# A change to a kernel

A Trainium2 kernel in Tile. Each change is traced through the code before it is run; then its result is given, and at the end why.

## The inputs

From the reference program:

~~~python
kernel_name = 'mk_xattn_ffn_d1_seqx_r4_750c02'
~~~

The reference program's inputs, by name, type and shape:

~~~text
x: float32 [16, 128, 512]
ctx_2048: float32 [16, 128, 512]
L0_xattn_w_in: float32 [384, 128]
L0_xattn_b_in: float32 [384]
L0_xattn_w_out: float32 [128, 128]
L0_xattn_b_out: float32 [128]
L0_xattn_w_ct: float32 [128, 128]
L0_xattn_b_ct: float32 [128]
L0_ffn_Wr: float32 [16, 512]
L0_ffn_bias: float32 [16]
L0_ffn_Wg: float32 [16, 512, 256]
L0_ffn_Wu: float32 [16, 512, 256]
L0_ffn_Wd: float32 [16, 256, 512]
L0_ffn_sWg: float32 [512, 256]
L0_ffn_sWu: float32 [512, 256]
L0_ffn_sWd: float32 [256, 512]
~~~

## The kernel

This version passes the check below. Parts that the changes do not touch are left out, as marked.

~~~python
import heapq
import itertools
from contextlib import ExitStack
import concourse.bass as bass
import concourse.tile as tile
from concourse import mybir
from concourse.masks import make_identity
from concourse._compat import with_exitstack
F32 = mybir.dt.float32
F32R = mybir.dt.float32r
BF16 = mybir.dt.bfloat16
I32 = mybir.dt.int32
AF = mybir.ActivationFunctionType
ALU = mybir.AluOpType
AX = mybir.AxisListType
PSUM = bass.MemoryType.PSUM
P = 128
BAND = 64
HEADS = 8
TOPK = 2
MASK = -1e30
LN_EPS = 1e-5
W_EPS = 1e-9
FL_B3 = 0
FL_Y = 0
FL_XR = 0
FL_MASK = ()
CAPACITY = (512, 448, 416, 384, 352, 320, 320, 288, 272, 256, 256, 256, 224, 208, 192, 160)
@with_exitstack
def xattn_moe_kernel(
    ctx: ExitStack,
    tc: tile.TileContext,
    x: bass.AP,
    enc: bass.AP,
    w_inT: bass.AP,
    b_in: bass.AP,
# ... lines 37 to 49 left out
):
    nc = tc.nc
    V = nc.vector
    N, E, T = x.shape
    assert E == P and T == 4 * P
    D = E // HEADS
    B = BAND
    NB = T // B
    NP = HEADS // 2
    SCALE = 1.0 / D**0.5
    NX, H, I = Wg.shape
    HC, IC = H // P, I // P
    GR = 4
    NG = N // GR
    ROWS = N * P
    WX = H + 4
    CAPS = CAPACITY
    NT = [-(-c // P) for c in CAPS]
    NTM = max(NT)
    FAR = float(1 << 20)
    parts = [(0, 0), (0, 1), (0, 2), (1, 0), (1, 1), (2, 0)]
    NS = len(parts) * D
    NK = P - 2
    const = ctx.enter_context(tc.tile_pool(name="const", bufs=1))
    f2 = ctx.enter_context(tc.tile_pool(name="f2", bufs=2))
    yp = ctx.enter_context(tc.tile_pool(name="yp", bufs=3))
    fp = ctx.enter_context(tc.tile_pool(name="fp", bufs=1))
    raws = ctx.enter_context(tc.tile_pool(name="raw", bufs=4))
    wa = ctx.enter_context(tc.tile_pool(name="wa", bufs=1))
    xq = ctx.enter_context(tc.tile_pool(name="xq", bufs=1))
    early = ctx.enter_context(ExitStack())
    sk = early.enter_context(tc.tile_pool(name="sk", bufs=1))
    ap = early.enter_context(tc.tile_pool(name="ap", bufs=4))
    xp = early.enter_context(tc.tile_pool(name="xp", bufs=5))
    dr = ctx.enter_context(tc.tile_pool(name="dr", bufs=1, space=bass.MemoryType.DRAM))
    dr2 = ctx.enter_context(tc.tile_pool(name="dr2", bufs=2, space=bass.MemoryType.DRAM))
    xrows = dr.tile([ROWS, WX], F32, tag="xrows", name="xrows")
    def f32(t):
        return t.bitcast(F32)
    acc = {}
    live = {}
    def late(start, wanted=True, at=("stacks", 1)):
        if wanted and at in live:
            with tc.issue_after(live[at]):
                return start()
        return start()
    def load_x(n):
        acc[n] = xp.tile([P, T], F32, tag="x", name=f"x{n}")
        late(lambda: nc.sync.dma_start(acc[n], x[n]), n > 2, ("stacks", 0 if n == 3 else 1))
    wi = const.tile([P, 3 * E], F32, tag="wi", name="wi")
    wo = const.tile([P, E], F32, tag="wo", name="wo")
    wc = const.tile([P, E], F32, tag="wc", name="wc")
    wr = const.tile([P, HC, NX], F32, tag="wr", name="wr")
    bin_ = const.tile([P, 3], F32, tag="bin", name="bin")
    bo = const.tile([P, 1], F32, tag="bo", name="bo")
    bc = const.tile([P, 1], F32, tag="bc", name="bc")
    rb = const.tile([P, NX], F32, tag="rb", name="rb")
    load_x(0)
    nc.scalar.dma_start(wi, w_inT)
    nc.scalar.dma_start(bin_, b_in.rearrange("(k p) -> p k", p=P))
    load_x(1)
# ... lines 111 to 114 left out
    ):
        nc.sync.dma_start(dst, src)
    mhalf = const.tile([P, N], F32, tag="mhalf", name="mhalf")
    nc.gpsimd.memset(mhalf, -0.5)
    ident = const.tile([P, P], F32, tag="ident", name="ident")
    make_identity(nc, ident)
    identb = const.tile([P, P], BF16, tag="identb", name="identb")
    V.tensor_copy(identb, ident)
    keep = const.tile([P, 2, B], BF16, tag="keep", name="keep")
# ... lines 124 to 134 left out
    hide = const.tile([P, 2, B], BF16, tag="hide", name="hide")
    V.tensor_scalar(hide, keep, -1.0, -MASK, ALU.add, ALU.mult)
    hide3 = const.tile([P, 3 * B], BF16, tag="hide3", name="hide3")
# ... lines 138 to 140 left out
    onesb = const.tile([P, 2 * D], F32, tag="onesb", name="onesb")
    V.memset(onesb, 0.0)
    for g in range(2):
        V.memset(onesb[B * g : B * (g + 1), D * g : D * (g + 1)], 1.0)
    wr2 = const.tile([P, HC, 2 * NX], F32R, tag="wr2", name="wr2")
    rank = const.tile([P, NX], F32, tag="rank", name="rank")
    iota = const.tile([P, NX], F32, tag="iota", name="iota")
    upper = const.tile([P, P], BF16, tag="upper", name="upper")
    ones = const.tile([P, P], BF16, tag="ones", name="ones")
    numi = const.tile([P, P], I32, tag="numi", name="numi")
    nums = const.tile([P, P], F32, tag="nums", name="nums")
    pidi = const.tile([P, 1], I32, tag="pidi", name="pidi")
    pid = const.tile([P, 1], F32, tag="pid", name="pid")
    tok = const.tile([P, N], F32, tag="tok", name="tok")
    tile1 = const.tile([P, TOPK, N], F32, tag="tile1", name="tile1")
    jp = const.tile([P, NTM], F32, tag="jp", name="jp")
    trash = const.tile([P, NTM], F32, tag="trash", name="trash")
    stack = const.tile([2 * NX, NX], F32, tag="stack", name="stack")
    nc.gpsimd.memset(ones, 1.0)
    def constants():
        with tc.issue_after(live[True, 0]):
            nc.gpsimd.iota(numi, pattern=[[1, P]], base=0, channel_multiplier=0)
            nc.gpsimd.iota(pidi, pattern=[[0, 1]], base=0, channel_multiplier=1)
            for n in range(N):
                nc.gpsimd.memset(tile1[:, :, n : n + 1], float(n + 1))
        nc.gpsimd.memset(upper, 1.0)
        nc.gpsimd.affine_select(
            out=upper, in_=upper, compare_op=ALU.is_gt, fill=0.0,
            base=0, pattern=[[1, P]], channel_multiplier=-1,
        )
        V.tensor_copy(nums, numi)
        V.tensor_copy(pid, pidi)
        V.tensor_copy(iota, nums[:, 0:NX])
        V.tensor_scalar(rank, iota, -1.0, float(NX), ALU.mult, ALU.add)
        for n in range(N):
            V.tensor_scalar(tok[:, n : n + 1], pid, float(P * n), None, ALU.add)
        for j in range(NTM):
            V.tensor_scalar(jp[:, j : j + 1], pid, float(P * j), None, ALU.add)
        V.tensor_scalar(trash, jp, float(ROWS), None, ALU.add)
        make_identity(nc, stack[0:NX, :])
        nc.sync.dma_start(stack[NX : 2 * NX, :], stack[0:NX, :])
        V.tensor_copy(wr2[:, :, 0:NX], wr)
        V.tensor_tensor(wr2[:, :, NX:], wr, f32(wr2[:, :, 0:NX]), ALU.subtract)
        yield 1.0
    cnt = const.tile([P, NX], F32, tag="cnt", name="cnt")
    hot0 = const.tile([P, NX], F32, tag="hot0", name="hot0")
    e0 = const.tile([P, 1], F32, tag="e0", name="e0")
    e0i = const.tile([P, 1], I32, tag="e0i", name="e0i")
    mv1 = const.tile([P, N, 2], F32, tag="mv1", name="mv1")
    mv2 = const.tile([P, N, 2], F32, tag="mv2", name="mv2")
    rs1 = const.tile([P, N], F32, tag="rs1", name="rs1")
    rs2 = const.tile([P, N], F32, tag="rs2", name="rs2")
    def stats(src, mv, rs, n):
        s6 = f2.tile([P, 6], F32, tag="st", name="st")
        V.bn_stats(s6, src)
        V.bn_aggr(mv[:, n, :], s6)
        yield 0.7
        one = slice(n, n + 1)
        nc.gpsimd.tensor_scalar(rs[:, one], mv[:, n, 1:2], LN_EPS, None, ALU.add)
        last = nc.gpsimd.tensor_tensor(rs[:, one], rs[:, one], mhalf[:, 0:1], ALU.pow)
        live[rs is rs1, n] = last.ins
    def normalise(dst, src, mv, rs, n, act=False):
        if act:
            nb = f2.tile([P, 1], F32, tag="nb", name="nb")
            V.scalar_tensor_tensor(nb, mv[:, n, 0:1], -1.0, rs[:, n : n + 1], ALU.mult, ALU.mult)
            nc.scalar.activation(dst, src, AF.Identity, bias=nb, scale=rs[:, n : n + 1])
            return
        V.tensor_scalar(dst, src, mv[:, n, 0:1], rs[:, n : n + 1], ALU.subtract, ALU.mult)
    pool = {}
    WN = HC * I
    def load(k, *mats):
        raw = [raws.tile([P, WN], F32, tag="raw", name=f"raw{k}_{j}") for j in range(3)]
        for t, w in zip(raw, mats):
            nc.sync.dma_start(t.rearrange("p (c i) -> p c i", i=w.shape[-1]), w)
        return raw
    def load_dyn(k, ap):
        v = nc.values_load(
            ap, engines=(mybir.EngineType.SP,), min_val=0, max_val=NX - 1,
            skip_runtime_bounds_check_because="the number of an expert: a sum over a one-hot row",
        )
        return load(
            k, Wg[bass.ds(v, 1)].rearrange("o (c p) i -> p (o c) i", p=P),
            Wu[bass.ds(v, 1)].rearrange("o (c p) i -> p (o c) i", p=P),
            Wd[bass.ds(v, 1)].rearrange("o (c p) h -> p (o c) h", p=P),
        )
    def split_w(pool, k, raw, engines):
        hi = pool.tile([P, 3 * WN], F32R, tag="whi", name=f"whi{k}")
        lo = pool.tile([P, 3 * WN], F32R, tag="wlo", name=f"wlo{k}")
        for j in range(3):
            s = slice(WN * j, WN * (j + 1))
            nc.scalar.copy(hi[:, s], raw[j])
            engines[j].tensor_tensor(lo[:, s], raw[j], f32(hi[:, s]), ALU.subtract)
        return hi, lo
    def views(w):
        return (
            w[:, 0:WN].rearrange("p (c i) -> p c i", c=HC),
            w[:, WN : 2 * WN].rearrange("p (c i) -> p c i", c=HC),
            w[:, 2 * WN :].rearrange("p (c h) -> p c h", c=IC),
        )
    def turn(px, hi, lo, src, m, cols):
        for c in range(HC):
            nc.tensor.transpose(px[:, c, 0:m], src[0:m, P * c : P * (c + 1)], ident[0:m, 0:m])
        yield 0.7
        nc.scalar.copy(hi[:, :, cols], px[:, :, 0:m])
        yield 0.7
        V.tensor_tensor(lo[:, :, cols], px[:, :, 0:m], f32(hi[:, :, cols]), ALU.subtract)
    def urgent(process, offset=None):
        while True:
            with tc.high_priority(offset=offset):
                wait = next(process, None)
            if wait is None:
                return
            yield wait
    def weave(*processes):
        queue = [(at, i, p) for i, (at, p) in enumerate(processes)]
        heapq.heapify(queue)
        serial = itertools.count(len(queue))
        while queue:
            at, i, p = heapq.heappop(queue)
            for wait in p:
                if isinstance(wait, (int, float)):
                    heapq.heappush(queue, (at + wait, i, p))
                    break
                heapq.heappush(queue, (at, next(serial), wait))
    def up(name, bank, w, x, n, h, after=None):
        whi, wlo = views(w[0]), views(w[1])
        xhi, xlo = x
        hhi, hlo = h
        for i in range(IC):
            ic = slice(P * i, P * (i + 1))
            ps = []
            for j in range(2):
                ps.append(bank(f"gu{name}_{i}_{j}")[:, 0:n])
                steps = [(a, b, c) for c in range(HC) for a, b in ((whi, xhi), (whi, xlo), (wlo, xhi))]
                for s, (a, b, c) in enumerate(steps):
                    nc.tensor.matmul(
                        ps[j], a[j][:, c, ic], b[:, c, 0:n], start=(s == 0), stop=(s == len(steps) - 1)
                    )
                    if s % 4 == 3:
                        yield 0.9
                if j == 0:
                    ht = pool["x"].tile([P, T], F32, tag="h", name=f"h{name}_{i}")[:, 0:n]
                    silu = nc.scalar.activation(ht, ps[0], AF.Silu)
                    if after is not None:
                        with tc.issue_after(silu.ins):
                            after()
            V.tensor_tensor(ht, ht, ps[1], ALU.mult)
            yield 0.7
            nc.scalar.copy(hhi[:, i, 0:n], ht)
            yield 0.7
            V.tensor_tensor(hlo[:, i, 0:n], ht, f32(hhi[:, i, 0:n]), ALU.subtract)
    def new_h(name):
        return (
            pool["x"].tile([P, IC, T], F32R, tag="hhi", name=f"hhi{name}"),
            pool["x"].tile([P, IC, T], F32R, tag="hlo", name=f"hlo{name}"),
        )
    def down(py, w, h, lo, m):
        whi, wlo = views(w[0])[2], views(w[1])[2]
        hhi, hlo = h
        steps = [(a, b, i) for i in range(IC) for a, b in ((hhi, whi), (hhi, wlo), (hlo, whi))]
        for s, (a, b, i) in enumerate(steps):
            nc.tensor.matmul(
                py[0:m, :], a[:, i, lo : lo + m], b[:, i, :],
                start=(s == 0), stop=(s == len(steps) - 1),
            )
    def clear():
        zero = yp.tile([P, H], F32, tag="y", name="zero")
        nc.gpsimd.memset(zero, 0.0)
        for j in range(NTM):
            late(lambda: nc.sync.dma_start(out[ROWS + P * j : ROWS + P * (j + 1), :], zero))
        yield 1.0
    hot = fp.tile([P, TOPK, N, NX], F32, tag="hot", name="hot")
    place = fp.tile([P, 2, TOPK, N], F32, tag="place", name="place")
    sel = fp.tile([P, N, NX], BF16, tag="sel", name="sel")
    run = fp.tile([P, N + 1, NX], BF16, tag="run", name="run")
    tag4 = fp.tile([P, N, 4], F32, tag="tag4", name="tag4")
    table = fp.tile([P, 2, NX * NTM], F32, tag="table", name="table")
    V.memset(run[:, 0, :], 0.0)
    def over(t, shape, axis):
        if len(t.shape) == 3:
            t = t.rearrange("p (o n) e -> p o n e", o=1)
        elif axis == 1:
            t = t.rearrange("p (o e) -> p o e", o=1)
        else:
            t = t.rearrange("p (n o) -> p n o", o=1)
        return t.to_broadcast(shape)
    def route(b, bank, xhi, xlo):
# ... lines 328 to 330 left out
        for c in range(HC):
            nc.tensor.matmul(pl[0 : 2 * NX], wr2[:, c, :], xhi[:, c, :], start=(c == 0), stop=False)
            nc.tensor.matmul(
                pl[0 : 2 * NX], wr2[:, c, :], xlo[:, c, :], start=False, stop=(c == HC - 1)
            )
        yield 2.0
        lt = pool["x"].tile([2 * NX, GR * P], F32, tag="lt", name=f"lt{b}")
        nc.scalar.copy(lt, pl[0 : 2 * NX])
        yield 1.0
        pt = bank(f"pt{b}")[:, 0 : GR * NX].rearrange("p (n e) -> p n e", n=GR)
        for i in range(GR):
            nc.tensor.matmul(pt[:, i, :], lt[:, P * i : P * (i + 1)], stack, start=True, stop=True)
        yield 1.0
        def wide(name, dt=F32):
            return f2.tile(S3, dt, tag=name, name=f"{name}{b}")
        def thin(name, dt=F32):
            return f2.tile([P, GR], dt, tag=name, name=f"{name}{b}")
# ... lines 348 to 350 left out
        rankb = over(rank, S3, 1)
        V.tensor_tensor(lg, pt, over(rb, S3, 1), ALU.add)
        V.tensor_reduce(tot, lg, AX.X, ALU.max)
        V.tensor_tensor(lg, lg, over(tot, S3, 2), ALU.subtract)
        yield 0.5
        nc.scalar.activation(pb, lg, AF.Exp)
        yield 0.8
        V.tensor_reduce(tot, pb, AX.X, ALU.add)
        V.reciprocal(tot, tot)
        V.tensor_tensor(pb, pb, over(tot, S3, 2), ALU.mult)
        for k in range(TOPK):
            yield 0.4
            V.tensor_reduce(val[k], pb, AX.X, ALU.max)
            V.tensor_tensor(tmp, pb, over(val[k], S3, 2), ALU.is_equal)
            V.tensor_tensor(tmp, tmp, rankb, ALU.mult)
            yield 0.4
            V.tensor_reduce(key, tmp, AX.X, ALU.max)
            V.tensor_tensor(hot[:, k, g0, :], rankb, over(key, S3, 2), ALU.is_equal)
            if k == 0:
# ... lines 370 to 372 left out
        V.tensor_tensor(tot, val[0], val[1], ALU.add)
        V.tensor_scalar(tot, tot, W_EPS, None, ALU.add)
        V.reciprocal(tot, tot)
        for k in range(TOPK):
            V.tensor_tensor(tag4[:, g0, 2 + k], val[k], tot, ALU.mult)
        V.tensor_copy(tag4[:, g0, 0], tok[:, g0])
        nc.sync.dma_start(
            xrows[P * GR * b : P * GR * (b + 1), H:].rearrange("(n p) w -> p n w", p=P),
            tag4[:, g0, :],
# ... lines 382 to 387 left out
        pp = bank(f"pp{b}")[:, 0 : GR * NX].rearrange("p (n e) -> p n e", n=GR)
        nc.tensor.matmul(pp, upper, sel[:, g0, :], start=True, stop=False)
        nc.tensor.matmul(pp, ones, run[:, g0, :], start=False, stop=True)
        yield 0.6
        pos = f2.tile([P, TOPK, GR], F32, tag="pos", name=f"pos{b}")
        posi = f2.tile([P, TOPK, GR], I32, tag="posi", name=f"posi{b}")
        pari = f2.tile([P, 2, TOPK, GR], I32, tag="pari", name=f"pari{b}")
# ... lines 395 to 398 left out
        V.tensor_copy(posi, pos)
        V.tensor_scalar(pari[:, 0], posi, 7, None, ALU.logical_shift_right)
        V.tensor_scalar(pari[:, 1], posi, P - 1, None, ALU.bitwise_and)
        for j in range(2):
            V.tensor_copy(place[:, j, :, g0], pari[:, j])
        row1 = pool["x"].tile([P, TOPK, GR, P], BF16, tag="row1", name=f"row1_{b}")
        til1 = f2.tile([P, TOPK, GR, NTM], F32, tag="til1", name=f"til1_{b}")
        both = pool["x"].tile([P, TOPK, GR, 2, NX * NTM], BF16, tag="both", name=f"both{b}")
        one = pool["x"].tile([P, GR, NX, NTM], F32, tag="one", name=f"one{b}")
        for k in range(TOPK):
# ... lines 409 to 428 left out
            )
            V.tensor_scalar(both[:, k, :, 1, :], flat, pid, None, ALU.mult)
        yield 1.5
        ptab = bank(f"tab{b}")[:, 0 : 2 * NX * NTM]
        for s in range(TOPK * GR):
            nc.tensor.matmul(
                ptab, row1.rearrange("p k n r -> p (k n) r")[:, s, :],
                both.rearrange("p k n t c -> p (k n) (t c)")[:, s, :],
                start=(s == 0), stop=(s == TOPK * GR - 1),
            )
        yield 1.2
        flat = table.rearrange("p t c -> p (t c)")
        if b == 0:
            V.tensor_copy(flat, ptab)
        else:
            V.tensor_tensor(flat, ptab, flat, ALU.add)
    pool["x"] = early.enter_context(tc.tile_pool(name="ax", bufs=1))
    a1 = early.enter_context(tc.tile_pool(name="a1", bufs=1))
    a2 = early.enter_context(tc.tile_pool(name="a2", bufs=2))
    ps_s = early.enter_context(tc.tile_pool(name="ps_s", bufs=4, space=PSUM))
    ps_o = early.enter_context(tc.tile_pool(name="ps_o", bufs=1, space=PSUM))
    ps_m = early.enter_context(tc.tile_pool(name="ps_m", bufs=2, space=PSUM))
    def exp_ln():
        nc.scalar.preload_act_table_set("natural_log_exp_and_others")
    LATE = 2
    xts = {
        (b, i): dr.tile([P, HC * GR * P], F32, tag=f"xt{-b}_{i}", name=f"xt{-b}_{i}")
        for b in range(-LATE, -1) for i in range(2)
    }
    exp_ln()
    NST = 3
    qst, kst = {}, {}
    for i in (1, 2, 0):
        qst[i] = sk.tile([P, HEADS, T], BF16, tag=f"q{i}", name=f"qst{i}")
        kst[i] = sk.tile([P, HEADS, T], BF16, tag=f"k{i}", name=f"kst{i}")
    vbs = [sk.tile([P, NB, NP, 2 * D], F32, tag=f"v{i}", name=f"vb{i}") for i in range(2)]
    def blank(i, *engines):
        for t, engine in zip((kst[i], qst[i]), engines):
            engine.memset(f32(t[NS:]), 0.0)
        for j in range(2):
            nc.sync.dma_start(
                kst[i][NK + j : NK + j + 1].rearrange("o h (a c) -> o (h a) c", c=P),
                ones[0 : HEADS * T // P, :],
            )
    def blanks():
        with tc.issue_after(live[True, 0]):
            for t in vbs:
                for g in range(2):
                    nc.gpsimd.memset(t[B * g : B * (g + 1), :, :, D * (1 - g) : D * (2 - g)], 0.0)
        yield PERIOD
        with tc.issue_after(live[True, 1]):
            blank(1, nc.gpsimd, nc.gpsimd)
            blank(2, nc.gpsimd, nc.gpsimd)
    blank(0, V, nc.gpsimd)
    def bank(name):
        return ps_m.tile([P, T], F32, tag="m", name=name)
    bo2 = const.tile([P, 1], F32, tag="bo2", name="bo2")
    won = const.tile([P, E], F32, tag="won", name="won")
    V.tensor_scalar(won, wo, -1.0, None, ALU.mult)
    pb = bank("pb")[:, 0:1]
    nc.tensor.matmul(pb, wo, bin_[:, 2:3], start=True, stop=True)
    V.tensor_tensor(bo2, pb, bo, ALU.add)
    def fetch_x(n):
        load_x(n)
        yield 1.0
    def split_shared():
        raw = late(lambda: load(
            "s", sWg.rearrange("(c p) i -> p c i", p=P), sWu.rearrange("(c p) i -> p c i", p=P),
            sWd.rearrange("(c p) h -> p c h", p=P),
        ))
        yield 10.0
        live["sw"] = split_w(wa, "s", raw, (nc.gpsimd,) * 3)
    def project(n):
        xn = a2.tile([P, T], F32, tag="xn", name=f"xn{n}")
        live["xn", n] = xn
        yield from stats(acc[n], mv1, rs1, n)
        yield 1.2 * SLACK
        normalise(xn, acc[n], mv1, rs1, n)
        yield 1.0 * SLACK
        sp = []
        for which in range(2):
            ps = bank(f"p{which}{n}")
            nc.tensor.matmul(ps, wi[:, E * which : E * (which + 1)], xn, start=True, stop=True)
            yield 1.0 * SLACK
            b3 = a1.tile([P, 3, T], BF16, tag=f"b{which}", name=f"b{which}_{n}")
            r = a1.tile([P, T], F32, tag="r", name=f"r{which}_{n}")
            bias = bin_[:, which : which + 1]
            nc.scalar.activation(b3[:, 0], ps, AF.Identity, bias=bias)
            yield 0.8 * SLACK
            V.scalar_tensor_tensor(r, ps, bias, b3[:, 0], ALU.add, ALU.subtract)
            yield 0.9 * SLACK
            nc.scalar.copy(b3[:, 1], r)
            yield 0.8 * SLACK
            (nc.gpsimd if FL_B3 else V).tensor_tensor(b3[:, 2], r, b3[:, 1], ALU.subtract)
            sp.append(dr2.tile([3, D, HEADS * T], BF16, tag=f"sp{which}", name=f"sp{which}_{n}"))
            nc.sync.dma_start(sp[which].rearrange("r d (h t) -> (d h) r t", h=HEADS), b3)
        for which in range(2):
            dst = (qst, kst)[which][n % NST].rearrange("p h t -> p (h t)")
            for r, m in ((0, 3), (3, 2), (5, 1)):
                if which == 0:
                    src = sp[0][(0, 3, 5).index(r)]
                    src = src.rearrange("(o d) f -> o d f", o=1).to_broadcast([m, D, HEADS * T])
                else:
                    src = sp[1][0:m].rearrange("r d f -> (r d) f")
                last = nc.sync.dma_start(dst[D * r : D * (r + m)], src)
        live["stacks", n] = last.ins
    def values(n):
        xn = live.pop(("xn", n))
        pv = bank(f"pv{n}").rearrange("p (b c) -> p b c", b=NB)
        wv = wi[:, 2 * E :].rearrange("p (j g d) -> p g j d", g=2, d=D)
        for b in range(NB):
            for g in range(2):
                nc.tensor.matmul(
                    pv[B * g : B * (g + 1), b, :], xn[:, B * b : B * (b + 1)], wv[:, g],
                    start=True, stop=True,
                )
        yield 1.5
        vb = vbs[n % 2]
        for g in range(2):
            rows = slice(B * g, B * (g + 1))
            nc.scalar.copy(
                vb[rows, :, :, D * g : D * (g + 1)],
                pv[rows].rearrange("p b (j d) -> p b j d", d=D),
            )
            yield 0.6
    def window(b):
        return (B if b == 0 else 0), (2 * B if b == NB - 1 else 3 * B)
    def maxima(n):
        mx = a2.tile([P, NP, NB], F32, tag="mx", name=f"mx{n}")
        q, k = qst[n % NST], kst[n % NST]
        for b in range(NB):
            lo, hi = window(b)
            k0 = B * (b - 1)
            for u in range(2):
                ps = ps_s.tile([P, 2, 3 * B], F32, tag="s", name=f"s{n}_{b}_{u}")
                dve = (2 * b + u) % 16 in FL_MASK
                for i in range(2):
                    for g in range(2):
                        h = NP * g + 2 * u + i
                        nc.tensor.matmul(
                            ps[B * g : B * (g + 1), i, lo:hi], q[0:NK, h, B * b : B * (b + 1)],
                            k[0:NK, h, k0 + lo : k0 + hi], start=(i == 0), stop=dve,
                            skip_group_check=True,
                        )
                if dve:
                    junk = a1.tile([P, 3 * B], BF16, tag="junk", name=f"junk{n}_{b}_{u}")
                    for i in range(2):
                        V.tensor_tensor_reduce(
                            out=junk[:, lo:hi], in0=ps[:, i, lo:hi], in1=hide3[:, lo:hi], scale=1.0,
                            scalar=2 * MASK, op0=ALU.add, op1=ALU.max,
                            accum_out=mx[:, 2 * u + i, b : b + 1],
                        )
                else:
                    for s in range(2):
                        if (s == 0 and b == 0) or (s == 1 and b == NB - 1):
                            continue
                        nc.tensor.matmul(
                            ps[:, :, 2 * B * s : 2 * B * s + B], identb,
                            hide[:, s : s + 1, :].to_broadcast([P, 2, B]), start=False, stop=True,
                            skip_group_check=True,
                        )
                    V.tensor_reduce(mx[:, 2 * u : 2 * u + 2, b], ps[:, :, lo:hi], AX.X, ALU.max)
                yield PACE_M
        yield 0.6
        pm = bank(f"pm{n}")[0 : HEADS * NB, 0:B]
        for g in range(2):
            rows = slice(B * g, B * (g + 1))
            nc.tensor.matmul(
                pm[NP * NB * g : NP * NB * (g + 1)], mx[rows].rearrange("p j b -> p (j b)"),
                ident[rows, rows], start=True, stop=True,
            )
        yield 0.5
        mb = a2.tile([HEADS * NB, 2, B], BF16, tag="mb", name=f"mb{n}")
        V.tensor_scalar(mb[:, 0], pm, -1.0, None, ALU.mult)
        V.scalar_tensor_tensor(mb[:, 1], pm, -1.0, mb[:, 0], ALU.mult, ALU.subtract)
        for i in range(2):
            nc.sync.dma_start(
                q[NK + i : NK + i + 1].rearrange("o h (b q) -> o (h b) q", q=B), mb[:, i]
            )
    def weigh(n):
        q, k = qst[n % NST], kst[n % NST]
        for b in range(NB):
            lo, hi = window(b)
            q0 = B * (b - 1)
            pt = ap.tile([P, NP, 3 * B], F32, tag="pt", name=f"pt{n}_{b}")
            live["pt", n, b] = pt
            for u in range(2):
                ps = ps_s.tile([P, 2, 3 * B], F32, tag="s", name=f"t{n}_{b}_{u}")
                for i in range(2):
                    for g in range(2):
                        h = NP * g + 2 * u + i
                        nc.tensor.matmul(
                            ps[B * g : B * (g + 1), i, lo:hi],
                            k[:, h, B * b : B * (b + 1)],
                            q[:, h, q0 + lo : q0 + hi], start=True, stop=True,
                        )
                nc.scalar.activation(
                    pt[:, 2 * u : 2 * u + 2, lo:hi], ps[:, :, lo:hi], AF.Exp, scale=SCALE
                )
                yield PACE / (2 * NB) if u == 0 else 0
            sides = slice(1 if b == 0 else 0, 1 if b == NB - 1 else 2)
            side = pt.rearrange("p j (a c) -> p j a c", c=B)[:, :, 0::2, :][:, :, sides]
            nc.gpsimd.tensor_tensor(
                side, side, over(keep[:, sides], [P, NP, sides.stop - sides.start, B], 1), ALU.mult
            )
            yield PACE / (2 * NB)
    def attend(n):
        o = ps_o.tile([P, T], F32, tag="o", name=f"o{n}")
        z = ps_o.tile([P, T], F32, tag="z", name=f"z{n}")
        vb = vbs[n % 2]
        for b in range(NB):
            lo, hi = window(b)
            q0 = B * (b - 1)
            pt = live.pop(("pt", n, b))
            for ps, w in ((o, vb[:, b]), (z, None)):
                for j in range(NP):
                    nc.tensor.matmul(
                        ps[2 * D * j : 2 * D * (j + 1), q0 + lo : q0 + hi],
                        onesb if w is None else w[:, j, :], pt[:, j, lo:hi],
                        start=(b == 0), stop=(b == NB - 1), skip_group_check=True,
                    )
                yield PACE / (2 * NB)
        yield 0.8 * SLACK
        rec = a2.tile([P, T], F32, tag="rec", name=f"rec{n}")
        nc.scalar.activation(rec, z, AF.Ln)
        yield 0.6 * SLACK
        nc.scalar.activation(rec, rec, AF.Exp, scale=-1.0)
        ec = a1.tile([P, T], F32, tag="ec", name=f"ec{n}")
        late(lambda: nc.sync.dma_start(ec, enc[n]))
        yield 1.0 * SLACK
        y = a2.tile([P, T], F32, tag="yg", name=f"yg{n}")
        V.tensor_tensor(y, z, rec, ALU.mult)
        yield 0.7 * SLACK
        V.tensor_tensor(rec, o, rec, ALU.mult)
        yield 0.7 * SLACK
        V.scalar_tensor_tensor(rec, y, -2.0, rec, ALU.add, ALU.mult)
        yield 1.2 * SLACK
        pz = bank(f"pz{n}")
        nc.tensor.matmul(pz, won, rec, start=True, stop=True)
        yield 1.2 * SLACK
        nc.scalar.activation(y, pz, AF.Relu, bias=bo2)
        yield 0.9 * SLACK
        (nc.gpsimd if FL_Y else V).tensor_tensor(y, y, ec, ALU.mult)
        yield 1.2 * SLACK
        pc = bank(f"pc{n}")
        nc.tensor.matmul(pc, wc, y, start=True, stop=True)
        yield 1.2 * SLACK
        V.scalar_tensor_tensor(acc[n], pc, bc, acc[n], ALU.add, ALU.add)
        yield 0.7 * SLACK
        yield from stats(acc[n], mv2, rs2, n)
        yield 1.5 * SLACK
        i, b = n % GR, n // GR
        if i == 0:
            live["xt", b] = (
                xq.tile([P, HC, GR * P], F32R, tag="xhi", name=f"xhi{b}"),
                xq.tile([P, HC, GR * P], F32R, tag="xlo", name=f"xlo{b}"),
            )
        xr = a1.tile([P, H], F32, tag="xr", name=f"xr{n}")
        normalise(xr, acc[n], mv2, rs2, n, FL_XR)
        nc.sync.dma_start(xrows[P * n : P * (n + 1), 0:H], xr)
        nc.sync.dma_start(out[P * n : P * (n + 1), :], acc[n])
        yield 0.8 * SLACK
        px = bank(f"px{n}").rearrange("p (c m) -> p c m", c=HC)
        yield from turn(px, *live["xt", b], xr, P, slice(P * i, P * (i + 1)))
        if i == GR - 1:
            yield 1.0
# ... lines 695 to 698 left out
            elif b < NG - 1:
                for i in range(2):
                    nc.sync.dma_start(xts[b - NG, i], f32(live["xt", b][i]).rearrange("p c t -> p (c t)"))
    def routes(b):
        yield from route(b, bank, *live["xt", b])
        if b == NG - 2:
            pf = bank("pf")[:, 0:NX]
            nc.tensor.matmul(pf, ones, run[:, N - GR, :], start=True, stop=True)
            yield 1.0
            f1, f2_ = (f2.tile([P, NX], F32, tag=t, name=t) for t in ("f1", "f2"))
            V.scalar_tensor_tensor(f1, pf, float(NX), rank, ALU.mult, ALU.add)
            V.tensor_reduce(e0, f1, AX.X, ALU.max)
            V.tensor_scalar(hot0, f1, e0, None, ALU.is_equal)
            V.tensor_tensor(f2_, hot0, iota, ALU.mult)
            V.tensor_reduce(e0, f2_, AX.X, ALU.add)
            V.tensor_copy(e0i, e0)
            yield 2.0
            live["raw0"] = load_dyn(0, e0i[0:1, :])
    def add_shared(n, py):
        ys = yp.tile([P, H], F32, tag="y", name=f"ysb{n}")
        nc.scalar.copy(ys, py)
        nc.gpsimd.dma_start(out[P * n : P * (n + 1), :], ys, accum_op=ALU.add)
    def shared(b):
        h = new_h(f"s{b}")
        yield from up(f"s{b}", bank, live["sw"], live.pop(("xt", b)), GR * P, h, exp_ln)
        yield 1.0
        for m in range(GR):
            n = GR * b + m
            py = bank(f"ys{n}")
            down(py, live["sw"], h, P * m, P)
            yield 1.5
            add_shared(n, py)
    SLACK = 2.0
    PERIOD, PACE, PACE_M = 21.0, 20.0, 0.8
    todo = [(-1.9 * PERIOD, blanks()), (-1.0 * PERIOD, constants()), (PERIOD, split_shared()), (1.5 * PERIOD, clear())]
    for n in range(N):
        if n > 1:
            todo.append(((n - 2) * PERIOD - 15.0, fetch_x(n)))
        todo.append(((n - 2) * PERIOD, urgent(project(n)) if n < 2 else project(n)))
        todo.append(((n - 1) * PERIOD + 9.0, values(n)))
        todo.append(((n - 1) * PERIOD + 1.0, maxima(n)))
        todo.append((n * PERIOD, weigh(n)))
        todo.append((n * PERIOD + 5.0, attend(n)))
    weave(*todo)
    pc = bank("pc")[:, 0:NX]
    nc.tensor.matmul(pc, ones, run[:, N - GR, :], start=True, stop=False)
    for n in range(N - GR, N):
        nc.tensor.matmul(pc, ones, sel[:, n, :], start=False, stop=(n == N - 1))
    V.tensor_copy(cnt, pc)
    early.close()
    reuse = dict(reuse_waits="tile")
    pool["x"] = ctx.enter_context(tc.tile_pool(name="ex", bufs=2, **reuse))
    wb = ctx.enter_context(tc.tile_pool(name="wb", bufs=1, **reuse))
    xg = ctx.enter_context(tc.tile_pool(name="xg", bufs=1, **reuse))
    ep = ctx.enter_context(tc.tile_pool(name="ep", bufs=1, **reuse))
    ps_g = ctx.enter_context(tc.tile_pool(name="ps_g", bufs=4, space=PSUM, **reuse))
    ps_y = ctx.enter_context(tc.tile_pool(name="ps_y", bufs=2, space=PSUM, **reuse))
    ps_x = ctx.enter_context(tc.tile_pool(name="ps_x", bufs=2, space=PSUM, **reuse))
    def bank_g(name):
        return ps_g.tile([P, T], F32, tag="g", name=name)
    def bank_x(name):
        return ps_x.tile([P, HC, P], F32, tag="x", name=name)
    def bank_y(name):
        return ps_y.tile([P, H], F32, tag="y", name=name)
    SQ = [P, NX, NX]
    def ew(name, dt=F32, shape=None):
        return ep.tile(shape or [P, NX], dt, tag=name, name=name)
    ckey, before, order, crank = (ew(k) for k in ("ckey", "before", "order", "crank"))
# ... lines 767 to 783 left out
    )
    def listed(lo, hi):
        n = hi - lo
        r, s3 = slice(lo, hi), [P, n, NTM]
        V.tensor_reduce(tab[:, r], pick[:, r], AX.X, ALU.add)
        V.tensor_tensor(vm[:, r], over(jp, s3, 1), over(crank[:, r], s3, 2), ALU.is_lt)
        V.scalar_tensor_tensor(gi[:, r], tab[:, r], -float(P), vm[:, r], ALU.add, ALU.mult)
        V.tensor_scalar(tr[:, r], vm[:, r], -1.0, 1.0, ALU.mult, ALU.add)
        V.tensor_tensor(tr[:, r], tr[:, r], over(trash, s3, 1), ALU.mult)
# ... lines 793 to 797 left out
    NBUF = 3
    xgs = [xg.tile([P, NTM, WX], F32, tag=f"xgs{i}", name=f"xgs{i}") for i in range(NBUF)]
    for t in xgs:
        nc.gpsimd.memset(t[:, :, H:], 0.0)
    def fetch(dst, index):
        nc.gpsimd.indirect_dma_start(
            out=dst, out_offset=None, in_=xrows,
            in_offset=bass.IndirectOffsetOnAxis(ap=index, axis=0),
        )
    def rest():
        V.tensor_tensor(hotr, big, over(cnt, SQ, 1), ALU.mult)
        V.tensor_reduce(crank[:, 1:], hotr[:, 1:], AX.X, ALU.add)
        for j in range(NTM):
            V.tensor_tensor(pick[:, 1:, j, :], big[:, 1:], over(ids[:, j, :], [P, NX - 1, NX], 1), ALU.mult)
        listed(1, NX)
    def tile_rows(r):
        cap = GR * P if r < 0 else CAPS[r]
        return [(j, min(P, cap - P * j)) for j in range(-(-cap // P))]
    def gather(r):
        t = xgs[r % NBUF]
        for j, m in tile_rows(r):
            fetch(t[0:m, j, :], gi[0:m, r, j : j + 1])
        return t
    def tags(name, t, nt, er, vmr, trr):
        w = f2.tile([P, NTM], F32, tag="w", name=f"w{name}")
        w2 = f2.tile([P, NTM], F32, tag="w2", name=f"w2{name}")
        ti = f2.tile([P, NTM], I32, tag="ti", name=f"ti{name}")
        s = slice(0, nt)
        V.scalar_tensor_tensor(w[:, s], t[:, s, H + 1], er, t[:, s, H + 2], ALU.is_equal, ALU.mult)
        V.scalar_tensor_tensor(w2[:, s], t[:, s, H + 1], er, t[:, s, H + 3], ALU.not_equal, ALU.mult)
        V.tensor_tensor(w[:, s], w[:, s], w2[:, s], ALU.add)
        V.tensor_tensor(w[:, s], w[:, s], vmr, ALU.mult)
        V.tensor_tensor(w2[:, s], t[:, s, H], vmr, ALU.mult)
        V.tensor_tensor(ti[:, s], w2[:, s], trr, ALU.add)
        return w, ti
    def new_x(name):
        return (
            pool["x"].tile([P, HC, T], F32R, tag="xhi", name=f"xhi{name}"),
            pool["x"].tile([P, HC, T], F32R, tag="xlo", name=f"xlo{name}"),
        )
    def turn_all(r):
        if r == -1:
            return live["xt", NG - 1]
        x2 = new_x(f"r{r}")
        if r < 0:
            for i in range(2):
                nc.sync.dma_start(f32(x2[i]).rearrange("p c t -> p (c t)"), xts[r, i])
            return x2
        t = gs[r]
        for j, m in tile_rows(r):
            weave((0.0, turn(bank_x(f"px{r}_{j}"), *x2, t[:, j, :], m, slice(P * j, P * j + m))))
        return x2
    def add_rows(y, index):
        return nc.gpsimd.indirect_dma_start(
            out=out, out_offset=bass.IndirectOffsetOnAxis(ap=index, axis=0),
            in_=y, in_offset=None, compute_op=ALU.add,
        )
    def finish_down(r, w, h, tg):
        for j, m in tile_rows(r):
# ... lines 857 to 862 left out
            y = yp.tile([P, H], F32, tag="y", name=f"yr{r}_{j}")
# ... lines 864 to 868 left out
    SPLITTERS = (nc.vector, nc.vector, nc.gpsimd)
    ws, gs, xs2, tg = {}, {}, {}, {}
    def prep(r):
        if r < 0:
            ws[r] = live["sw"]
        else:
            gs[r] = gather(r)
            ws[r] = load_dyn(r, orderi[0:1, r : r + 1]) if r else live["raw0"]
            if r == 0:
                rest()
    def split(r):
        if r >= 0:
            ws[r] = split_w((wb, wa)[r % 2], r, ws[r], SPLITTERS)
# ... lines 882 to 900 left out
    NJ = ROWS // P
    S = [P, NX, NJ]
# ... lines 903 to 931 left out
    def dot(name, a, b):
        o = f2.tile([P, 1], F32, tag=name, name=name)
        m = f2.tile([P, NX], F32, tag=name + "m", name=name + "m")
        V.tensor_tensor(m, a, b, ALU.mult)
        V.tensor_reduce(o, m, AX.X, ALU.add)
        return o
    def col(name, dt=F32):
        return f2.tile([P, 1], dt, tag=name, name=name)
    with tc.For_i(0, total, 1):
        m1 = f2.tile([P, NX], F32, tag="m1", name="m1")
        m2 = f2.tile([P, NX], F32, tag="m2", name="m2")
# ... lines 943 to 946 left out
        er, at = dot("er", m1, order), dot("at", m1, otile)
        cap, left = dot("cap", m1, caps), dot("left", m1, crank)
        eri, slot, vo, v2, to = col("eri", I32), col("slot"), col("vo"), col("v2"), col("to")
# ... lines 950 to 959 left out
        for k in range(TOPK):
            mine = f2.tile([P, N], F32, tag="mine", name=f"mine{k}")
            here = f2.tile([P, N], F32, tag="here", name=f"here{k}")
# ... lines 963 to 966 left out
            two = f2.tile([P, N, 2], BF16, tag="two", name=f"two{k}")
            V.tensor_tensor(two[:, :, 0], mine, tile1[:, k], ALU.mult)
            V.tensor_scalar(two[:, :, 1], mine, pid, None, ALU.mult)
            for g in range(NG):
                row1 = pool["x"].tile([P, GR, P], BF16, tag="row1", name=f"rowo{k}_{g}")
# ... lines 972 to 980 left out
        idt = f2.tile([P, 2], F32, tag="idt", name="idt")
# ... lines 982 to 994 left out
        py = bank_y("yo")
        down(py, w, h, 0, P)
        y = yp.tile([P, H], F32, tag="y", name="yo")
        nc.scalar.activation(y, py, AF.Copy, scale=wt[:, 0:1])
        add_rows(y, ti[:, 0:1])
def trash_rows():
    return P * max(*(-(-c // P) for c in CAPACITY))
def kernel(**inputs):
# ... lines 1003 to 1031 left out
    for name, v in laid.items():
        v = np.ascontiguousarray(v)
        arrays[f"in_{name}_dram"] = v
        args.append(
            nc.dram_tensor(
# ... lines 1037 to 1039 left out
    args.append(nc.dram_tensor("out_0_dram", (n * e + trash_rows(), t), F32, kind="ExternalOutput").ap())
# ... lines 1041 to 1045 left out
~~~

## The check

Each version is built for the chip and then run in the instruction-level simulator with its race detector on. The run must end, and the outputs must be finite and agree with the reference within bounds. A version can fail by a data race, a semaphore race, a deadlock, NaN or inf, wrong values, a read of memory that it has not written, or a refusal by the build. The simulator fills memory that was never written with NaN and refuses most reads of bytes that still belong to an earlier tile. Tile gives a tile its slot at its first write; tiles of one tag take their slots in the order in which the code first writes them, while other ready work may be reordered; a deadlock over slots is found when the kernel is built. The race detector takes semaphore waits and drains, with what follows from them, as order. Queue order serves between TensorE's matmuls and transposes, except in the row-tile case below; on another engine it does not order a compute instruction's write after an earlier compute instruction's read, whatever the distance. It also counts as data races, when nothing orders them, two engines on one PSUM bank and 32-partition quadrant, reads included; two matmuls from different row tiles of one tiling mode into one bank and quadrant; and two Pool instructions in which different Q7 cores both read or both write the same 16 partitions, the cores being counted from each operand's start partition. A wait on an engine's compute instruction covers its earlier compute instructions. Most reads of SBUF or PSUM bytes last written under another tensor's name are refused, padding included.

## Change 1, to the kernel above

~~~diff
--- before.py
+++ after.py
@@ -88,14 +88,14 @@
         return t.bitcast(F32)
     acc = {}
     live = {}
-    def late(start, wanted=True, at=("stacks", 1)):
+    def late(start, wanted=True, at=("maxima", 0)):
         if wanted and at in live:
             with tc.issue_after(live[at]):
                 return start()
         return start()
     def load_x(n):
         acc[n] = xp.tile([P, T], F32, tag="x", name=f"x{n}")
-        late(lambda: nc.sync.dma_start(acc[n], x[n]), n > 2, ("stacks", 0 if n == 3 else 1))
+        late(lambda: nc.sync.dma_start(acc[n], x[n]), n > 2, ("stacks", 1) if n == 3 else ("maxima", 0))
     wi = const.tile([P, 3 * E], F32, tag="wi", name="wi")
     wo = const.tile([P, E], F32, tag="wo", name="wo")
     wc = const.tile([P, E], F32, tag="wc", name="wc")
@@ -307,7 +307,7 @@
         zero = yp.tile([P, H], F32, tag="y", name="zero")
         nc.gpsimd.memset(zero, 0.0)
         for j in range(NTM):
-            late(lambda: nc.sync.dma_start(out[ROWS + P * j : ROWS + P * (j + 1), :], zero))
+            late(lambda: nc.sync.dma_start(out[ROWS + P * j : ROWS + P * (j + 1), :], zero), at=("maxima", 2 + j))
         yield 1.0
     hot = fp.tile([P, TOPK, N, NX], F32, tag="hot", name="hot")
     place = fp.tile([P, 2, TOPK, N], F32, tag="place", name="place")
@@ -602,9 +602,10 @@
         V.tensor_scalar(mb[:, 0], pm, -1.0, None, ALU.mult)
         V.scalar_tensor_tensor(mb[:, 1], pm, -1.0, mb[:, 0], ALU.mult, ALU.subtract)
         for i in range(2):
-            nc.sync.dma_start(
+            last = nc.sync.dma_start(
                 q[NK + i : NK + i + 1].rearrange("o h (b q) -> o (h b) q", q=B), mb[:, i]
             )
+        live["maxima", n] = last.ins
     def weigh(n):
         q, k = qst[n % NST], kst[n % NST]
         for b in range(NB):
@@ -729,8 +730,8 @@
             yield 1.5
             add_shared(n, py)
     SLACK = 2.0
-    PERIOD, PACE, PACE_M = 21.0, 20.0, 0.8
-    todo = [(-1.9 * PERIOD, blanks()), (-1.0 * PERIOD, constants()), (PERIOD, split_shared()), (1.5 * PERIOD, clear())]
+    PERIOD, PACE, PACE_M = 20, 20.0, 0.8
+    todo = [(-1.9 * PERIOD, blanks()), (-1.0 * PERIOD, constants()), (PERIOD, split_shared()), (5 * PERIOD, clear())]
     for n in range(N):
         if n > 1:
             todo.append(((n - 2) * PERIOD - 15.0, fetch_x(n)))
@@ -739,7 +740,8 @@
         todo.append(((n - 1) * PERIOD + 1.0, maxima(n)))
         todo.append((n * PERIOD, weigh(n)))
         todo.append((n * PERIOD + 5.0, attend(n)))
-    weave(*todo)
+    with tc.manual_schedule(engines={mybir.EngineType.PE, mybir.EngineType.DVE}):
+        weave(*todo)
     pc = bank("pc")[:, 0:NX]
     nc.tensor.matmul(pc, ones, run[:, N - GR, :], start=True, stop=False)
     for n in range(N - GR, N):
~~~

### Trace

1. The diff, hunk by hunk.
 - `late` takes the default key `("maxima", 0)`. `load_x` uses `("stacks", 1)` for n = 3 and `("maxima", 0)` above that. Tag x (5 slots), and through the default key tags raw (4) and ec (1); SP edges only.
 - `clear` attaches its four stores to `("maxima", 2 + j)`. Tile zero of tag y, trash rows of `out`.
 - `maxima` keeps its last SP DMA in `live["maxima", n]`. No new bytes.
 - PERIOD goes from 21.0 to 20, and `clear` starts at 5 * PERIOD. Only emission positions move.
 - `weave(*todo)` is wrapped in `tc.manual_schedule` for PE and DVE. Every pool written in the weave is touched by this: PSUM tags s (4), m (2), o and z (1 each).

2. Keys. Does each key exist when it is looked up? `maxima(0)` starts at -19; sixteen yields of 0.8, then 0.6 and 0.5, bring its DMAs to -4.6. `fetch_x(4)` runs at 2*20 - 15 = 25 and `split_shared` at 20, both later. `project(1)` starts at -20 and takes 19.1, so `("stacks", 1)` is set at -0.9, before `fetch_x(3)` at 5. With max(CAPS) = 512, NTM = 4, so `clear` needs maxima 2 to 5; `maxima(5)` starts at 81 and ends by 95.4, before 100. All are found, and `if wanted and at in live` would in any case skip a missing one.

3. Can the new SP edges form a loop? `load_x(4)` goes behind the mask row DMAs of image 0, which need x0 only. The store of `zero` for j = 3 goes behind the DMAs of maxima 5, which need x5 and its stacks; those were emitted before 100 and do not read `zero`. Each edge points backwards in emission. `zero` is memset by Pool in full, [P, H], before its stores read it. The later scatter-adds into the trash rows come after the weave. No fault here.

4. x slots. x(n+5) is emitted at (n+3)*20 - 15 = 20n + 45, while `attend(n)` last reads `acc[n]` near 20n + 49. The write is a DMA on SP, which is outside the named engines, and its first DVE reader, `project(n+5)`, sits at 20n + 60. The reads at 49 therefore need nothing from that load.

5. What does the wrapper change for order? Without it, ready work on PE and DVE may be reordered around an instruction that waits for a slot. With it, the name and the engine set say that these two engines keep the written order; the Trainium skill does not say, and the definition is not printed. Under that reading, every slot taken on PE before its release on DVE has to be examined.

6. Tag m, two banks, steady period with `project(n)` at 0:
 - p0 from 5.1 (matmul) to 8.7 (DVE `scalar_tensor_tensor`), and p1 from 12.1 to 15.7.
 - pv from 9.0 to 11.1, released by ACT.
 - pm from 14.4 to 14.9, released by DVE.
 - From earlier images' `attend`: pz from 15.0 to 17.4, pc from 1.6 to 4.0, px from 10.7 to 12.1.
 At 10.7 pv and px are live, two banks. At 14.4 p1 and pm, and at 15.0 p1 and pz. Three are not reached by these; `route` and `up` add more at their own times, partly left out, so this tag stays open.

7. Tag s, four banks: maxima and weigh emit the matmuls and the reader within one step, without a yield between. A fifth allocation always follows the reader of the first in written order. This closes for both engines.

8. Tags o and z, one bank each: `o = ps_o.tile([P, T], F32, tag="o"...)`. NB = 512/64 = 8. `attend(n)` starts at 20n + 5 and yields PACE/(2*NB) = 1.25 twice per b, so its loop lasts 8 * 2.5 = 20 and ends at 20n + 25. `attend(n+1)` starts at 20(n+1) + 5 = 20n + 25 and at once emits `nc.tensor.matmul(ps[...], ..., start=(b == 0)...)` into o of image n+1.

9. When is o of image n released? From 20n + 25: +1.6 Ln on ACT (26.6), +1.2 Exp (27.8), +2.0 `V.tensor_tensor(y, z, rec, ALU.mult)` (29.8), +1.4 `V.tensor_tensor(rec, o, rec, ALU.mult)` (31.2). The last reader of o is on DVE at 31.2, written 6.2 units after the PE write that needs its slot.

10. For n = 0: PE reaches the first matmul of `attend(1)` at 25 and waits for the DVE read of o0 at 31.2. Does DVE reach 31.2 without PE instructions that come after 25? `maxima(2)` starts at 21 and emits one block each 0.8: 25.8, 26.6, and on to about 31. Each block has new PE matmuls into `ps` and then `V.tensor_reduce(mx[...], ps[:, :, lo:hi], AX.X, ALU.max)` (FL_MASK is empty, so dve is False). `project(3)` also emits its p0 matmul at 25.1 and the DVE read at 28.7. These DVE instructions precede the o0 read in written order and need PE work behind the waiting matmul.

11. The cycle: PE at `attend(1)` waits for the DVE read of o0; that read stands behind the reduce of 25.8; that reduce waits for PE matmuls behind `attend(1)`. Could a second bank break it? ps_o has bufs=1; m takes 2 and s takes 4, which with o and z are all eight banks. Could `attend` be emitted later? Its start is `n * PERIOD + 5.0`, and nothing printed delays it. At PERIOD 21 the start of image 1 was at 26, still before 31.2; there PE could run the maxima matmuls first, a freedom that written order removes.

12. Middle and last: the same 6.2-unit inversion recurs for every pair of images while maxima or project of a later image is active. The first pair already suffices.

13. Weighing. The keys, SP edges, x slots and tag s hold. Tag m is open through left-out lines. The o slot gives a cycle certain on every schedule in which PE and DVE keep written order, and it would be met when slots are assigned at the build. The remaining doubt is what the wrapper really fixes. The forecast is a deadlock.

Verdict before the run: it deadlocks (chance of passing: 17 in 100).

### Result

The version deadlocked.

~~~text
DeadlockException: Deadlock detected!
Tile ec1_1406 (needed by I-1407, InstDMACopy from kernel.py::658) is waiting for a slot of tag 'ec' of pool 'a1' (bufs=1); all of that tag's slots are held by ec0_1012.
Tile x5_1345 (needed by I-1346, InstDMACopy from kernel.py::98) is waiting for a slot of tag 'x' of pool 'xp' (bufs=5); all of that tag's slots are held by x0_98, x1_102, x2_349, x3_585, x4_948.
Tile o1_942 (needed by I-944, InstMatmult from kernel.py::646) is waiting for a slot of tag 'o' of pool 'ps_o' (bufs=1); all of that tag's slots are held by o0_571.
If the tiles on a line above must be live at the same time, raise bufs= for their tag or give some of them another tag.
  line 1043, in kernel: with tile.TileContext(nc, schedule_with_timeline_sim=True) as tc:
~~~

## Trying a fix

Steps 9 to 11 found it: o1_942 waits at I-944 for o0_571, bufs=1, whose DVE read is written behind maxima reduces needing later PE matmuls. ec1_1406 and x5_1345 wait downstream. DVE in `engines=` closes the cycle; releasing DVE alone keeps PE's written order.

~~~diff
--- before.py
+++ after.py
@@ -741,5 +741,5 @@
         todo.append((n * PERIOD, weigh(n)))
         todo.append((n * PERIOD + 5.0, attend(n)))
-    with tc.manual_schedule(engines={mybir.EngineType.PE, mybir.EngineType.DVE}):
+    with tc.manual_schedule(engines={mybir.EngineType.PE}):
         weave(*todo)
     pc = bank("pc")[:, 0:NX]
~~~

The last read of o0 needs only z0, o0 and `rec`, all from PE work written before 25, so a free DVE can run it while PE waits. The same holds for p1, `pm` and `pc` in tag m. The risk is `xhi`, one slot: `px` of the next group holds a bank until `shared` has read the old tile, and that start is left out. PE order could then still deadlock; a pass is somewhat more likely. Chance of passing: 66 in 100.

The patched version passed the check.

The pass shows that freeing DVE is enough for the build to find a slot order, and the check finds no race. It does not prove tag m safe on other timings; the patched version was not run on a chip. For the check the patch cures the fault, since the o read no longer stands behind the later reduces. It gives up DVE's place in `engines=`. The risk seen in `xhi` rested on left-out lines.

## Why change 1 failed

The rule: the first write to a reused slot may wait only for reads that can run without instructions kept behind that write. Here it is broken through `bufs=1` of `ps_o` together with `tc.manual_schedule`, whose definition is not printed; the runs fit its keeping the named engines in written order. Before the change the inversion stood too (26 against 31.2), protected by free ordering of both engines.

On a chip. The build stops while the instructions are being ordered, so no program exists and nothing reaches a chip.

The trace in hindsight. Steps 8 to 11 decided it, and both runs bear them out: with DVE out of the set and PE still in it, the build finds an order.

Step 2's "to -4.6" is false: -19 + 12.8 + 0.6 + 0.5 = -5.1, as step 6's own 14.4 and 14.9 imply. `maxima(5)` ends at 94.9, within the stated 95.4. Neither changes a lookup.

Step 3's "which need x0 only" is false under kept order: `V.bn_stats` of image 1, written at -20, precedes the reduces of `maxima(0)` from -19 on, so x1 is needed too. With PE alone kept, the first projection matmul of image 1, at -14.9, still precedes the last maxima matmuls.

Step 5 guessed the wrapper's meaning, and the results support the guess. Step 6 left tag m open over left-out lines. That the message lists no tag m, and that the patched version passed with DVE free, does not prove that tag safe with both engines kept in order.

To carry over. When a change fixes the written order of one or more engines around a woven schedule, compare, for each tag, the emission time of the first write that reuses a slot with that of the last reader of the old tile. If the write comes first, look for work that the reader waits for, by data or by kept order on its engine, and that needs instructions kept behind the write.
